# A change to a kernel

A Trainium2 kernel in Tile. Each change is traced through the code before it is run; then its result is given, and at the end why.

## The inputs

The reference program's inputs, by name, type and shape:

~~~text
x: float32 [6250, 128]
src: int32 [206250]
dst: int32 [206250]
edge_attr_48: float32 [206250, 48]
L0_gnn_w_self: float32 [128, 128]
L0_gnn_w_neigh: float32 [128, 128]
L0_gnn_b_neigh: float32 [128]
L1_gnn_Wl: float32 [128, 128]
L1_gnn_bl: float32 [128]
L1_gnn_Wr: float32 [128, 128]
L1_gnn_gn_weight: float32 [128]
L1_gnn_gn_bias: float32 [128]
L1_gnn_mean_scale: float32 [128]
L2_gnn_W: float32 [3, 128, 128]
L2_gnn_att_src: float32 [3, 4, 32]
L2_gnn_att_dst: float32 [3, 4, 32]
L2_gnn_bias: float32 [3, 128]
L3_gnn_u: float32 [64, 16]
L3_gnn_W1: float32 [288, 256]
L3_gnn_b1: float32 [256]
L3_gnn_W2: float32 [256, 128]
L3_gnn_b2: float32 [128]
~~~

## The kernel

This version passes the check below. Parts that the changes do not touch are left out, as marked.

~~~python
from contextlib import ExitStack
import numpy as np
import concourse.bass as bass
import concourse.tile as tile
from concourse import mybir
F32 = mybir.dt.float32
F16 = mybir.dt.float16
BF16 = mybir.dt.bfloat16
F8 = mybir.dt.float8e4
I32 = mybir.dt.int32
I8 = mybir.dt.int8
AF = mybir.ActivationFunctionType
OP = mybir.AluOpType
AX = mybir.AxisListType
PSUM = bass.MemoryType.PSUM
DRAM = bass.MemoryType.DRAM
N = 6250
E = 206250
D = 128
P = 128
NB = 49
NP = NB * P
LAST = N - (NB - 1) * P
NG = NP // 2
NT = 25
SR = 12891
BIGD = 8191
HS = 4096.0
EPS = 1e-5
CH = 512
NCH = 13
BT = 16
DE = 48
EP = 1612
PIECE = 72
HALO = 72
SPLIT = 2
NH = 4
HC = 32
HW = 136
NCHK = 32
RB = [(40, 9), (0, 8), (8, 8), (16, 8), (24, 8), (32, 8)]
LOS = 2048.0
AHEAD = 3.0
LATE = 6
ESR = 16.0
TR = 8192
BIG = 3.3e38
def widths(total, step):
    out = []
    o = 0
    while o < total:
        out.append((o, min(step, total - o)))
        o += step
    return out
class K:
    pass
class Load:
    def __init__(self):
        self.p = self.d = self.a = 0.0
    def step(self, p):
        self.p = max(self.p + p, self.d, self.a)
        self.d = max(self.d, self.p - AHEAD)
        self.a = max(self.a, self.p - AHEAD)
    def add(self, d=0.0, a=0.0):
        self.d += d
        self.a += a
    def pick(self, d, a):
        if self.a + a <= self.d + d:
            self.a += a
            return True
        self.d += d
        return False
def build(ctx, tc, a, out, dbg=None):
    nc = tc.nc
    k = K()
    k.nc, k.tc, k.a, k.out, k.dbg = nc, tc, a, out, dbg or {}
    k.const = ctx.enter_context(tc.tile_pool(name="const", bufs=1))
    k.dram = ctx.enter_context(tc.tile_pool(name="dram", bufs=1, space=DRAM))
    constants(k)
    nc_state(k)
    with ExitStack() as s:
        phase_a(k, s)
    with ExitStack() as s:
        gat(k, s)
    general(k)
    return k
def nc_state(k):
    c = k.const
    k.es = [c.tile([P, NH, NB], F32, name=f"es{i}") for i in range(2)]
    k.ed = [c.tile([P, NH, NB], F32, name=f"ed{i}") for i in range(2)]
    k.mh = [c.tile([P, NCHK, NH], F32, name=f"mh{i}") for i in range(2)]
    k.hd = [k.dram.tile([P, NH, NB, 33], F32, name=f"hd{i}") for i in range(3)]
    k.edr = [k.dram.tile([NH * NB, P], F32, name=f"edr{i}") for i in range(3)]
    k.he = k.dram.tile([2, P, NP], F32, name="he")
    k.x2d = k.dram.tile([P, NB, D], F32, name="x2d")
def constants(k):
    nc, c = k.nc, k.const
    k.identf = c.tile([P, P], F32, name="identf")
    with tc_pool(k, "cj", 1) as p:
        jp = p.tile([P, P], I32, name="jp")
        nc.gpsimd.iota(jp, pattern=[[1, P]], base=0, channel_multiplier=-1)
        nc.vector.tensor_scalar(k.identf, jp, 0.0, None, op0=OP.is_equal)
    k.ident16 = c.tile([P, P], F16, name="ident16")
    nc.vector.tensor_copy(k.ident16, k.identf)
    k.negid16 = c.tile([P, P], F16, name="negid16")
    nc.vector.tensor_scalar(k.negid16, k.identf, -1.0, None, op0=OP.mult)
    k.onesf = c.tile([P, P], F32, name="onesf")
    nc.gpsimd.memset(k.onesf, 1.0)
    k.mhalf = c.tile([P, 8], F32, name="mhalf")
    nc.gpsimd.memset(k.mhalf, -0.5)
    def weight(name, shape):
        t = c.tile(shape, F32, name="w_" + name)
        nc.sync.dma_start(t, k.a[name])
        return t
    def row(name, n):
        t = c.tile([P, n], F32, name="r_" + name)
        src = k.a[name]
        nc.sync.dma_start(t, bass.AP(tensor=src.tensor, offset=src.offset, ap=[[0, P], [1, n]]))
        return t
    k.w_self = weight("w_self", [P, P])
    k.w_neigh = weight("w_neigh", [P, P])
    k.wlT = weight("wlT", [P, P])
    k.wrT = weight("wrT", [P, P])
    k.b_neigh = row("b_neigh", P)
    k.bl = row("bl", P)
    k.mean_scale = row("mean_scale", P)
    k.gn_w = row("gn_w", P)
    k.gn_b = row("gn_b", P)
    k.gbias = [row(f"gbias{i}", P) for i in range(3)]
    k.w1 = c.tile([P, 3, 2, P], F32, name="w1")
    w1 = k.a["w1"].rearrange("k (m c) -> k m c", m=2)
    nc.sync.dma_start(k.w1[:, 0], w1[:P])
    nc.sync.dma_start(k.w1[:96, 1], w1[P:P + 96])
    nc.sync.dma_start(k.w1[:48, 2], w1[P + 96:P + 144])
    k.w2 = c.tile([P, 2, P], F32, name="w2")
    nc.sync.dma_start(k.w2, k.a["w2"].rearrange("(m k) c -> k m c", m=2))
    k.b2 = row("b2", P)
    k.hb = c.tile([P, 2], F32, name="hb")
    nc.sync.dma_start(k.hb, k.a["b1"].rearrange("(m p) -> p m", m=2))
    k.wext = []
    with ExitStack() as s:
        q = s.enter_context(tc_pool(k, "cq", 1))
        ps = s.enter_context(tc_pool(k, "cps", 1, space=PSUM))
        w1u = q.tile([16, 2, P], F32, name="w1u")
        nc.sync.dma_start(w1u, w1[P + 144:])
        u0 = q.tile([16, 1], F32, name="u0")
        nc.sync.dma_start(u0, k.a["u"][0:1, :].rearrange("a b -> b a"))
        up = ps.tile([P, 2], F32, name="up")
# ... lines 150 to 152 left out
        for i in range(3):
            w = c.tile([P, HW], F32, name=f"wext{i}")
            wv = w[:, :NH * 33].rearrange("p (h c) -> p h c", c=33)
            nc.sync.dma_start(wv[:, :, :HC], k.a[f"gw{i}"].rearrange("p (h c) -> p h c", c=HC))
            wt = q.tile([P, P], F32, name=f"wt{i}")
            nc.sync.dma_start(wt, k.a[f"gwT{i}"])
            at = q.tile([P, 2 * NH], F32, name=f"att{i}")
            nc.sync.dma_start(at, k.a[f"att{i}"])
            wp = ps.tile([P, 2 * NH], F32, name="wp")
# ... lines 162 to 165 left out
def layer_norm(k, pool, x, nblk, scale, write):
    nc = k.nc
    st = pool.tile([P, nblk, 6], F32, name="ln_st")
    mv = pool.tile([P, nblk, 2], F32, name="ln_mv")
# ... lines 170 to 173 left out
    rs = pool.tile([P, nblk], F32, name="ln_rs")
    nb = pool.tile([P, nblk], F32, name="ln_nb")
# ... lines 176 to 182 left out
def phase_a(k, s):
    nc, tc, a = k.nc, k.tc, k.a
    k.keep = s.enter_context(tc.tile_pool(name="keep", bufs=1))
    keep = k.keep
    xx = k.xx = keep.tile([P, NB, D], F32, name="xx")
    h1 = k.h1 = keep.tile([P, NB, 2, D], F16, name="h1")
    base1 = k.base1 = keep.tile([P, NB, D], F32, name="base1")
# ... lines 190 to 193 left out
    for r in range(6):
        w = 1024 if r < 5 else 1152
        k.adram.append(k.dram.tile([NB, P, w], F8, name=f"adram{r}"))
    with ExitStack() as sa:
        wa = sa.enter_context(tc.tile_pool(name="wa", bufs=1))
        h0 = wa.tile([P, NB, 2, D], F16, name="h0")
        wk = sa.enter_context(tc_pool(k, "wk", 1, side="right"))
        keysT = wk.tile([P, NT, 2, P], F16, name="keysT")
        rdeg = k.const.tile([P, NB], F32, name="rdeg")
# ... lines 203 to 210 left out
def prep_edges(k, s, keysT):
    nc, tc, a = k.nc, k.tc, k.a
    q = s.enter_context(tc.tile_pool(name="pe1", bufs=1))
    q2 = s.enter_context(tc.tile_pool(name="pe2", bufs=2))
    ps = s.enter_context(tc.tile_pool(name="peps", bufs=2, space=PSUM))
    smp = q.tile([P, 13, 16], I32, name="smp")
    nc.scalar.dma_start(smp, a["samples"])
    smf = q.tile([P, 13, 16], F32, name="smf")
    nc.vector.tensor_copy(smf, smp)
    rhs = q.tile([P, 13, 9], F16, name="rhs")
    nc.gpsimd.memset(rhs[:, :, 0:1], 1.0)
    nc.vector.tensor_tensor(rhs[:, :, 1:9], smf[:, :, 0:8], smf[:, :, 8:16], op=OP.subtract)
    half = q.tile([P, 13, 1], I32, name="half")
    nc.vector.tensor_scalar(half, smp[:, :, 0:1], 1, None, op0=OP.logical_shift_right)
    halff = q.tile([P, 13], F32, name="halff")
    nc.vector.tensor_scalar(halff, half[:, :, 0], -1568.0, None, op0=OP.add)
    iog = q.tile([P, NG], F16, name="iog")
    nc.gpsimd.iota(iog, pattern=[[1, NG]], base=-1568, channel_multiplier=0, allow_small_or_imprecise_dtypes=True)
    cps = ps.tile([P, NT, 9], F32, name="cps")
    for cb in range(13):
        cmp = q2.tile([P, NG], F16, name="cmp")
# ... lines 232 to 236 left out
    g2 = q.tile([P, NT], F32, name="g2")
    nc.gpsimd.iota(g2, pattern=[[256, NT]], base=0, channel_multiplier=2, allow_small_or_imprecise_dtypes=True)
    cnt = q.tile([P, NT, 9], F32, name="cnt")
# ... lines 240 to 242 left out
    lt = q.tile([P, NT, 8], F32, name="lt")
    nc.vector.tensor_tensor(lt, cnt[:, :, 1:9], g2[:, :, None].to_broadcast([P, NT, 8]), op=OP.is_lt)
    r0 = q.tile([P, NT], F32, name="r0")
# ... lines 246 to 249 left out
    r0i = q.tile([P, NT], I32, name="r0i")
    nc.vector.tensor_copy(r0i, r0)
    cn = q.tile([P, NT, 3], F32, name="cn")
    for o, w in widths(NT, 5):
        win = q2.tile([P, 5, 2, P], I32, name="win")
# ... lines 255 to 259 left out
        dl = q2.tile([P, 5, P], F32, name="dl")[:, :w]
        nc.vector.tensor_tensor(dl, win[:, :w, 0, :], g2[:, o:o + w, None].to_broadcast(sh), op=OP.subtract)
        for j in range(3):
            lj = q2.tile([P, 5, P], F16, name="lj")[:, :w]
# ... lines 264 to 266 left out
        inv = q2.tile([P, 5, P], F32, name="inv")[:, :w]
        nc.vector.scalar_tensor_tensor(inv, dl, -1.0, dl, op0=OP.add, op1=OP.mult)
        nc.vector.scalar_tensor_tensor(dl, inv, 128.0, dl, op0=OP.mult, op1=OP.add)
        si = q2.tile([P, 5, P], I32, name="si")[:, :w]
        nc.vector.tensor_scalar(si, win[:, :w, 1, :], 7, None, op0=OP.logical_shift_right)
        rk = q2.tile([P, 5, P], F16, name="rk")[:, :w]
        nc.vector.scalar_tensor_tensor(rk, si, 2.0, dl, op0=OP.mult, op1=OP.add)
        si2 = q2.tile([P, 5, P], I32, name="si2")[:, :w]
        nc.vector.tensor_scalar(si2, win[:, :w, 1, :], 127, None, op0=OP.bitwise_and)
        sp = q2.tile([P, 5, P], F16, name="sp")[:, :w]
        nc.vector.tensor_copy(sp, si2)
        for i in range(w):
            tp = ps.tile([P, 2, P], F16, name="tp")
# ... lines 280 to 282 left out
    st = q.tile([P, 2, 2, NT], F32, name="st")
# ... lines 284 to 286 left out
    jq = q.tile([P, 64, 2], F32, name="jq")
    nc.gpsimd.iota(jq, pattern=[[-1, 64], [0, 2]], base=0, channel_multiplier=1, allow_small_or_imprecise_dtypes=True)
    sel = q.tile([P, 2, 2, P], F32, name="sel")
# ... lines 290 to 294 left out
    nd = ps.tile([P, 2, 2, NT], F32, name="nd")
# ... lines 296 to 299 left out
    deg = k.const.tile([P, 50], F32, name="deg")
    end = k.const.tile([P, 50], F32, name="end")
# ... lines 302 to 307 left out
    k.rdegs = k.const.tile([P, NB], F32, name="rdegs")
    nc.vector.tensor_scalar(k.rdegs, k.rdeg, 1.0 / HS, None, op0=OP.mult)
    bad = k.bad = k.const.tile([P, 8], F32, name="bad")
    nc.vector.memset(bad, 0.0)
    f1 = q.tile([P, NT], F32, name="f1")
    f2 = q.tile([P, NT], F32, name="f2")
# ... lines 314 to 319 left out
    f3 = q.tile([P, 50], F32, name="f3")
    nc.vector.tensor_scalar(f3, deg, float(HALO), None, op0=OP.is_gt)
    nc.vector.tensor_reduce(bad[:, 6:7], f3, axis=AX.X, op=OP.max)
def split(k, pool, hs, hl, n):
    nc = k.nc
    nc.scalar.copy(hl[:, :, 0, :], hs)
    nc.vector.tensor_tensor(hl[:, :, 1, :], hs, hl[:, :, 0, :], op=OP.subtract)
def prep_l0(k, s, h0):
    nc, tc = k.nc, k.tc
    q = s.enter_context(tc.tile_pool(name="pl", bufs=2))
    ps = s.enter_context(tc.tile_pool(name="plps", bufs=2, space=PSUM))
    for o, w in widths(NB, 4):
        hs = q.tile([P, 4, D], F32, name="hs")
        def write(b, rs, nb):
            nc.scalar.activation(hs[:, b, :], k.xx[:, o + b, :], AF.Relu, bias=nb, scale=rs)
        layer_norm(k, q, k.xx[:, o:o + w, :], w, HS, write)
        split(k, q, hs[:, :w, :], h0[:, o:o + w, :, :], w)
        run(self_term(k, q, ps, hs, w, k.w_self, k.b_neigh, k.xx[:, o:o + w, :], k.xx[:, o:o + w, :]))
def self_term(k, q, ps, hs, w, wt, bias, add, dst):
    nc = k.nc
    tp = ps.tile([P, 4, P], F32, name="tps")
# ... lines 341 to 343 left out
    hT = q.tile([P, 4, P], F32, name="hT")
    nc.scalar.mul(hT[:, :w, :], tp[:, :w, :], 1.0 / HS)
    yield
    mp = ps.tile([P, 4, P], F32, name="mps")
# ... lines 348 to 350 left out
    if add is None:
        nc.vector.tensor_tensor(dst, mp[:, :w, :], bias[:, None, :].to_broadcast([P, w, P]), op=OP.add)
    else:
        nc.gpsimd.tensor_tensor(add, add, bias[:, None, :].to_broadcast([P, w, P]), op=OP.add)
        nc.vector.tensor_tensor(dst, mp[:, :w, :], add, op=OP.add)
def aggregate(k, ag, a_t, h, o, b0, w):
    nc = k.nc
    cols = slice(b0 * P, (b0 + w) * P)
    for sb in range(NB):
        for i in range(2):
            nc.tensor.matmul(ag[:, cols], h[:, sb, i, :], a_t[:, sb, cols], start=(sb == 0 and i == 0), stop=False,
                             skip_group_check=True)
            if (2 * sb + i) * w % 4 == 0:
                yield
    for b in range(b0, b0 + w):
        for i in range(2):
            nc.tensor.matmul(ag[:, b * P:(b + 1) * P], h[:, o + b, i, :], k.negid16, start=False,
                             stop=(b == b0 + w - 1 and i == 1), skip_group_check=True)
    yield
class Work:
    def __init__(self):
        self.q = []
    def add(self, steps):
        self.q.append(steps)
    def run(self, n=None):
        while self.q and n != 0:
            if next(self.q[0], self) is self:
                self.q.pop(0)
            else:
                n = None if n is None else n - 1
def run(steps, n=None):
    while steps is not None and n != 0:
        if next(steps, steps) is steps:
            return
        n = None if n is None else n - 1
def build_a(k, s, keysT, h0):
    nc, tc = k.nc, k.tc
    c1 = s.enter_context(tc.tile_pool(name="ba1", bufs=1, side="right"))
    ap = s.enter_context(tc.tile_pool(name="baA", bufs=2))
    oh = s.enter_context(tc.tile_pool(name="baO", bufs=2, side="right"))
    q = s.enter_context(tc.tile_pool(name="baQ", bufs=1))
    pm = s.enter_context(tc.tile_pool(name="baM", bufs=2, space=PSUM))
    pg = s.enter_context(tc.tile_pool(name="baG", bufs=2, space=PSUM))
    pp = s.enter_context(tc.tile_pool(name="baP", bufs=1, space=PSUM))
    io = c1.tile([P, P, BT], F16, name="io")
    nc.gpsimd.iota(io, pattern=[[1, P], [0, BT]], base=0, channel_multiplier=0, allow_small_or_imprecise_dtypes=True)
    def onehots(c, at, wb, work, each, ready=None):
        for u in range(wb * 4):
            t, g0 = divmod(c * 256 + u * BT, P)
            L = oh.tile([P, P, BT], F16, name="L")
            R = oh.tile([P, 98, BT], F16, name="R")
            nc.vector.tensor_tensor(R, io[:, :98, :], keysT[:, t, 0, None, g0:g0 + BT].to_broadcast([P, 98, BT]),
                                    op=OP.is_equal)
            nc.vector.tensor_tensor(L, io, keysT[:, t, 1, None, g0:g0 + BT].to_broadcast([P, P, BT]),
                                    op=OP.is_equal)
            for v in range(2):
                M = pm.tile([P, 8, P], F32, name="M")
                for g in range(8):
                    nc.tensor.matmul(M[:, g, :98], L[:, :, v * 8 + g], R[:, :, v * 8 + g], start=True, stop=True,
                                     skip_group_check=True)
                col = u * 32 + v * 16
                nc.scalar.activation(at[:, :, col:col + 16].rearrange("p s (g j) -> p s g j", j=2),
                                     M[:, :, :98].rearrange("p g (s j) -> p s g j", j=2), AF.Copy, saturate=True)
                work.run(each)
            if u % 4 == 3:
                b = u // 4
                blk = at[:, 4 * c + b, b * P:(b + 1) * P]
                nc.vector.tensor_tensor(blk, blk, k.ident16, op=OP.add, saturate=False)
                if ready:
                    ready(b)
        r, h = (c // 2, c % 2) if c < 12 else (5, 2)
        nc.sync.dma_start(k.adram[r][:, :, h * CH:h * CH + wb * P].rearrange("s p w -> p s w"), at[:, :, :wb * P])
        if "A" in k.dbg:
            nc.sync.dma_start(k.dbg["A"][:, :, c * CH:c * CH + wb * P].rearrange("s p w -> p s w"), at[:, :, :wb * P])
    def finish(o, ag, wb):
        agT = q.tile([P, CH], F32, name="agT")
        nc.scalar.copy(agT[:, :wb * P], ag[:, :wb * P])
        yield
        mp = pp.tile([P, 4, P], F32, name="mps")
        for b in range(wb):
            nc.tensor.matmul(mp[:, b, :], agT[:, b * P:(b + 1) * P], k.w_neigh, start=True, stop=True)
        yield
        for b in range(wb):
            nc.vector.scalar_tensor_tensor(k.xx[:, o + b, :], mp[:, b, :], k.rdegs[:, o + b:o + b + 1],
                                           k.xx[:, o + b, :], op0=OP.mult, op1=OP.add)
        yield
        hs = q.tile([P, 4, D], F32, name="hs")
        def write(b, rs, nb):
            nc.scalar.activation(hs[:, b, :], k.xx[:, o + b, :], AF.Relu, bias=nb, scale=rs)
        layer_norm(k, q, k.xx[:, o:o + wb, :], wb, HS, write)
        if "x1" in k.dbg:
            nc.sync.dma_start(k.dbg["x1"][:, o:o + wb, :], k.xx[:, o:o + wb, :])
        yield
        split(k, q, hs[:, :wb, :], k.h1[:, o:o + wb, :, :], wb)
        yield
        yield from self_term(k, q, pp, hs, wb, k.wrT, k.bl, None, k.base1[:, o:o + wb, :])
        nc.vector.scalar_tensor_tensor(k.xx[:, o:o + wb, :], hs[:, :wb, :], 1.0 / HS, k.xx[:, o:o + wb, :],
                                       op0=OP.mult, op1=OP.add)
    work = Work()
    order = [NCH - 1] + list(range(NCH - 1))
    for n, c in enumerate(order):
        wb = min(4, NB - 4 * c)
        at = ap.tile([P, NB, CH], F8, name="at")
        last = n >= NCH - SPLIT
        ag = [pg.tile([P, CH], F32, name="ag") for _ in range(2 if last else 1)]
        def ready(b):
            if last:
                work.add(aggregate(k, ag[b // 3], at, h0, 4 * c, b, 1))
                if b >= 2:
                    o, w = (0, 3) if b == 2 else (3, 1)
                    work.add(finish(4 * c + o, ag[b // 3][:, o * P:], w))
            elif b % 2 or wb == 1:
                w = min(wb, 2)
                work.add(aggregate(k, ag[0], at, h0, 4 * c, b + 1 - w, w))
                if b == wb - 1:
                    work.add(finish(4 * c, ag[0], wb))
        onehots(c, at, wb, work, 2 if last else 2, ready)
    work.run()
def edge_scans(k, s):
    nc, a = k.nc, k.a
    q1 = s.enter_context(tc_pool(k, "es1", 1, side="right"))
    q3 = s.enter_context(tc_pool(k, "es3", 3, side="right"))
    q2 = s.enter_context(tc_pool(k, "es2", 2, side="right"))
    k.esum = k.dram.tile([P, EP, DE], F32, name="esum")
    k.emax = k.dram.tile([P, EP, DE], F32, name="emax")
    pieces = [(o - HALO, w) for o, w in widths(HALO + EP, PIECE)]
    assert pieces[1][0] == 0
    W = PIECE + 1
    fs = q1.tile([P, len(pieces), W], BF16, name="fs")
    fx = q1.tile([P, len(pieces), W], BF16, name="fx")
    src = a["edge_attr"]
    def load(i):
        o, n = pieces[i]
        mx = q3.tile([P, W, DE], F32, name="mx")
        nc.gpsimd.dma_start(mx[:, 1:n + 1, :].rearrange("p n f -> p (n f)"),
                            bass.AP(tensor=src.tensor, offset=src.offset + (o + HALO) * DE,
                                    ap=[[EP * DE, P], [1, n * DE]]))
        return mx
    def flags():
        n1 = HALO + EP + 1
        seq = q2.tile([P, W, DE], F32, name="sm").rearrange("p n f -> p (n f)")[:, :n1].bitcast(I32)
        nc.sync.dma_start(seq, a["dseq"])
        lt = q2.tile([P, W, DE], F32, name="sm").rearrange("p n f -> p (n f)")[:, :n1 - 1]
        nc.vector.tensor_tensor(lt, seq[:, 1:], seq[:, :-1], op=OP.is_lt)
        nc.vector.tensor_reduce(k.bad[:, 1:2], lt, axis=AX.X, op=OP.max)
        nc.vector.memset(fs, 0.0)
        m = (len(pieces) - 1) * PIECE
        nc.vector.tensor_tensor(fs[:, :len(pieces) - 1, 1:], seq[:, 1:m + 1].rearrange("p (i n) -> p i n", n=PIECE),
                                seq[:, :m].rearrange("p (i n) -> p i n", n=PIECE), op=OP.is_equal)
        n = pieces[-1][1]
        nc.vector.tensor_tensor(fs[:, len(pieces) - 1, 1:n + 1], seq[:, m + 1:m + n + 1], seq[:, m:m + n], op=OP.is_equal)
        nc.vector.tensor_scalar(fx, fs, 2.0, -1.0, op0=OP.mult, op1=OP.add)
        nc.vector.tensor_scalar(fx, fx, BIG, None, op0=OP.mult)
    nxt = load(0)
    flags()
    yield
    psm = pmx = None
    for i, (o, n) in enumerate(pieces):
        mx = nxt
        if i + 1 < len(pieces):
            nxt = load(i + 1)
        sm = q2.tile([P, W, DE], F32, name="sm")
        for t, prev, c0, f, op0, op1 in ((sm, psm, 0.0, fs, OP.mult, OP.add), (mx, pmx, -BIG, fx, OP.min, OP.max)):
            if prev is None:
                nc.vector.memset(mx[:, 0, :], c0)
            else:
                nc.vector.tensor_copy(mx[:, 0, :], prev)
            for c in range(DE):
                nc.vector.tensor_tensor_scan(t[:, :n + 1, c], f[:, i, :n + 1], mx[:, :n + 1, c], c0, op0=op0, op1=op1)
                if c % 4 == 3:
                    yield
            if o >= 0:
                nc.gpsimd.dma_start((k.esum if t is sm else k.emax)[:, o:o + n, :], t[:, 1:n + 1, :])
        psm, pmx = sm[:, n, :], mx[:, n, :]
        yield
def tc_pool(k, name, bufs, **kw):
    return k.tc.tile_pool(name=name, bufs=bufs, **kw)
def phase_b(k, s):
    pp = s.enter_context(tc_pool(k, "bP", 2, space=PSUM))
    p1 = s.enter_context(tc_pool(k, "bS", 1, space=PSUM))
    sums = p1.tile([P, 4, P], F32, name="sums")
    sqs = p1.tile([P, 4, P], F32, name="sqs")
    qs = s.enter_context(tc_pool(k, "bsh", 1))
    k.shift = qs.tile([P, P], F32, name="shift")
    scans = edge_scans(k, s)
    run(scans, 1)
    with ExitStack() as s1:
        second_layer(k, s1, pp, sums, sqs, scans)
    q = s.enter_context(tc_pool(k, "bN", 2))
    q1 = s.enter_context(tc_pool(k, "bN1", 1))
    pg = s.enter_context(tc_pool(k, "bNP", 4, space=PSUM))
    graph_norm(k, q1, q, pg, sums, sqs, scans)
    run(scans)
def second_layer(k, s, pp, sums, sqs, scans):
    nc = k.nc
    ap = s.enter_context(tc_pool(k, "bA", 6))
    q = s.enter_context(tc_pool(k, "bQ", 2))
    pg = s.enter_context(tc_pool(k, "bG", 2, space=PSUM))
    q1 = s.enter_context(tc_pool(k, "bQ1", 1))
    m8 = q1.tile([P, 1], F32, name="m8")
    nc.vector.memset(m8, -8.0)
    over = q1.tile([P, NCH * 7], F32, name="over")
    f = k.base1
    for c in range(NCH):
        wb = min(4, NB - 4 * c)
        o = 4 * c
        r, h = (c // 2, c % 2) if c < 12 else (5, 2)
        ag = pg.tile([P, CH], F32, name="ag")
        for t in range(7):
            at = ap.tile([P, 7, CH], F8, name="at")
            nc.sync.dma_start(at[:, :, :wb * P],
                              k.adram[r][7 * t:7 * t + 7, :, h * CH:h * CH + wb * P].rearrange("s p w -> p s w"))
            junk = q1.tile([P, 7, CH], F8, name="junk")
            nc.scalar.activation(junk[:, :, :wb * P], at[:, :, :wb * P], AF.Relu, bias=m8,
                                 accum_out=over[:, c * 7 + t:c * 7 + t + 1], saturate=False)
            for i in range(7):
                for v in range(2):
# ... lines 568 to 574 left out
        agT = q.tile([P, CH], F32, name="agT")
        nc.scalar.copy(agT[:, :wb * P], ag[:, :wb * P])
        mp = pp.tile([P, 4, P], F32, name="mps")
# ... lines 578 to 584 left out
        if c == 0:
            m0 = pp.tile([P, 4, P], F32, name="mps")
# ... lines 587 to 589 left out
        df = q.tile([P, 4, P], F32, name="df")
        nc.gpsimd.tensor_tensor(df[:, :wb, :], fv, k.shift[:, None, :].to_broadcast([P, wb, P]), op=OP.subtract)
        nc.scalar.activation(df[:, :wb, :], df[:, :wb, :], AF.Square)
        for acc, t in ((sums, fv), (sqs, df[:, :wb, :])):
            if wb == 4:
                nc.tensor.matmul(acc, k.onesf, t, start=(c == 0), stop=False, skip_group_check=True)
            else:
                nc.tensor.matmul(acc[:, 0, :], k.onesf[:LAST, :], t[:LAST, 0, :], start=False, stop=True,
                                 skip_group_check=True)
    nc.vector.tensor_reduce(k.bad[:, 2:3], over, axis=AX.X, op=OP.max)
def graph_norm(k, q1, q, pp, sums, sqs, scans):
    nc = k.nc
    f = k.base1
    def row(name):
        return q1.tile([P, P], F32, name=name)
# ... lines 605 to 624 left out
    mv = q1.tile([P, NB, 2], F32, name="mv")
    rs = q1.tile([P, NB], F32, name="rs")
    nb = q1.tile([P, NB], F32, name="nb")
    def one(o, w):
        bc = [P, w, P]
        x = k.xx[:, o:o + w, :]
        nc.gpsimd.tensor_tensor(f[:, o:o + w, :], f[:, o:o + w, :], va[:, None, :].to_broadcast(bc), op=OP.mult)
        nc.vector.tensor_tensor(x, x, t[:, None, :].to_broadcast(bc), op=OP.add)
        nc.vector.tensor_tensor(x, x, f[:, o:o + w, :], op=OP.add)
        nc.sync.dma_start(k.x2d[:, o:o + w, :], x)
        st = q.tile([P, 3, 6], F32, name="ln_st")
        for b in range(w):
            nc.vector.bn_stats(st[:, b, :], x[:, b, :])
        for b in range(w):
            nc.vector.bn_aggr(mv[:, o + b, :], st[:, b, :])
    def two(o, w):
        r = rs[:, o:o + w]
        nc.gpsimd.tensor_scalar(r, mv[:, o:o + w, 1], EPS, None, op0=OP.add)
        nc.gpsimd.tensor_tensor(r, r, k.mhalf[:, :w], op=OP.pow)
    def three(o, w, chunk):
        nc.vector.scalar_tensor_tensor(nb[:, o:o + w], mv[:, o:o + w, 0], -1.0, rs[:, o:o + w], op0=OP.mult, op1=OP.mult)
        hs = q.tile([P, 3, D], F32, name="hs2")
        for b in range(w):
            nc.scalar.activation(hs[:, b, :], k.xx[:, o + b, :], AF.Relu, bias=nb[:, o + b:o + b + 1],
                                 scale=rs[:, o + b:o + b + 1])
        return project(k, q, pp, hs, o, w, 0, chunk)
# ... lines 651 to 671 left out
def project(k, q, ps, hs, o, w, layer, chunk):
    nc = k.nc
    tp = ps.tile([P, 4, P], F32, name="mps")
    hT = q.tile([P, 3, P], F32, name="phT")
# ... lines 676 to 682 left out
    mp = ps.tile([P, 4, P], F32, name="mps").rearrange("p a b -> p (a b)")[:, :3 * HW].rearrange(
# ... lines 684 to 687 left out
    hc = q.tile([P, 3, HW], F32, name="phc")
# ... lines 689 to 714 left out
def layer_terms(k, pools, layer):
# ... lines 716 to 720 left out
    st = c.tile([P, 3 * NH], F32, name="st")
    nc.vector.tensor_reduce(st[:, 0:NH], es, axis=AX.X, op=OP.max)
    nc.vector.tensor_reduce(st[:, 2 * NH:], k.mh[j][:, :k.nchunk, :].rearrange("p c h -> p h c"), axis=AX.X, op=OP.max)
    v.nes = c.tile([P, NH, NB], F32, name="nes")
    nc.vector.tensor_scalar(v.nes, es, -1.0, None, op0=OP.mult)
    nc.vector.tensor_reduce(st[:, NH:2 * NH], v.nes, axis=AX.X, op=OP.max)
    t1 = pools.ps.tile([P, 4, P], F32, name="mps")
    nc.tensor.transpose(t1[:12, 0, :], st, k.identf)
    mx = c.tile([12, 1], F32, name="mx12")
    nc.vector.tensor_reduce(mx, t1[:12, 0, :], axis=AX.X, op=OP.max)
    dg = c.tile([12, 12], F32, name="dg")
    nc.vector.tensor_scalar(dg, k.identf[:12, :12], mx, None, op0=OP.mult)
    nc.tensor.matmul(t1[:, 1, :12], k.onesf[:12, :], dg, start=True, stop=True)
    mb = c.tile([P, 12], F32, name="mb")
# ... lines 735 to 737 left out
    rg = c.tile([P, NH], F32, name="rg")
# ... lines 739 to 741 left out
    cc = c.tile([P, NH], F32, name="cc")
# ... lines 743 to 745 left out
    M = mb[:, 0:NH, None].to_broadcast(bc)
    cb = cc[:, :, None].to_broadcast(bc)
    tm = c.tile([P, NH, NB], F32, name="tm")
    v.EF = c.tile([P, 2, NH, NB], F32, name="EF")
    E, F = v.EF[:, 0], v.EF[:, 1]
    v.eb = c.tile([P, NH, NB], F32, name="eb")
    v.fb = c.tile([P, NH, NB], F32, name="fb")
# ... lines 753 to 757 left out
    for u in range(2):
        t2 = pools.ps.tile([P, 4, P], F32, name="mps")
        nc.tensor.transpose(t2[:98, 0, :], ed.rearrange("p h b -> p (h b)")[:, u * 98:u * 98 + 98], k.identf)
        er = c.tile([98, P], F32, name="er")
        nc.scalar.copy(er, t2[:98, 0, :])
        nc.sync.dma_start(k.edr[layer][u * 98:u * 98 + 98, :], er)
    z = c.tile([P, NH, NB], F32, name="z")
# ... lines 765 to 770 left out
def source_load(k, q, layer, v, h):
    hc = q.tile([P, NB, 33], F32, name="hc")
    k.nc.sync.dma_start(hc, k.hd[layer][:, h, :, :])
    k.nc.vector.tensor_copy(hc[:, :, HC], v.hx[:, h:h + 1].to_broadcast([P, NB]))
    return hc
def source_terms(k, q, v, hc, x, h, t):
    nc = k.nc
    sh = [P, 7, 2, 33]
    vt = q.tile(sh, F32, name="vt")
    nc.vector.tensor_tensor(vt, hc[:, 7 * t:7 * t + 7, None, :].to_broadcast(sh),
                            v.EF[:, :, h, 7 * t:7 * t + 7].rearrange("p e b -> p b e")[:, :, :, None].to_broadcast(sh),
                            op=OP.mult)
    xv = x[:, h].rearrange("p b e l c -> p (b e) l c")
    vt = vt.rearrange("p b e c -> p (b e) c")
    nc.scalar.mul(xv[:, :, 0, :], vt, 1.0 / LOS)
    nc.vector.scalar_tensor_tensor(xv[:, :, 1, :], xv[:, :, 0, :], -LOS, vt, op0=OP.mult, op1=OP.add)
    k.load.add(1.1, 0.57)
def gat_layer(k, pools, layer):
    nc = k.nc
    v = layer_terms(k, pools, layer)
    X = [pools.X.tile([P, NH, 7, 2, 2, 33], F16, name=f"X{t}") for t in range(7)]
    with ExitStack() as s:
        q = s.enter_context(tc_pool(k, "gq", 1))
        q2 = s.enter_context(tc_pool(k, "gq2", 2)) if layer < 2 else None
        qx = pools.q
        k.chunk = 0
        load = k.load = Load()
        side = done = None
        extra = edge_part(k, s, pools) if layer == 0 else None
        q3 = s.enter_context(tc_pool(k, "gq3", 2)) if layer == 2 else None
        for r, (b0, nb) in enumerate(RB):
            first, last = r == 0, r == len(RB) - 1
            W = nb * P
            ad = k.adram[b0 // 8]
            A = []
            for t in range(7):
                at = pools.A.tile([P, 7, 9 * P], F8, name="at")
                nc.sync.dma_start(at[:, :, :W], ad[7 * t:7 * t + 7].rearrange("s p w -> p s w"))
                A.append(at)
            U = q.tile([P, 9, NH, 2, 33], F32, name="U")
            T = q.tile([P, 9, NH, 33], F32, name="T")
            o = q.tile([P, 9, P], F32, name="o")[:, :nb]
            if first:
                tf = (x for h in range(NH) for x in leaky_head(k, pools, A, X, T, nb, h))
                units, over = NH * (NB + LATE + 1), NH * NB
            else:
                tf = leaky_part(k, pools, A, X, T, nb)
                units, over = nb * NB + 2 * LATE + 1, (NH - 1) * NB - 8 if last else NH * NB
            every = 8 if layer < 2 else 7
            for h in range(NH):
                if last and h == NH - 1:
                    run(side)
                    run(tf)
# ... lines 824 to 828 left out
                eb = pools.ed.tile([P, 9 * P], F32, name="edb")[:, :W]
# ... lines 830 to 833 left out
                for sb in range(NB):
# ... lines 835 to 841 left out
                    m = pools.m.tile([P, 9 * P], I8, name="m")[:, :W]
                    if load.pick(0.13 + W * 5.2e-4, 0.187 + W * 8.33e-4):
                        nc.scalar.activation(m, eb, AF.Sign, bias=nes, scale=-1.0)
                    else:
                        nc.vector.tensor_scalar(m, eb, nes, -1.0, op0=OP.is_gt, op1=OP.mult)
                    G = pools.G.tile([P, 9 * P], F8, name="G")[:, :W]
# ... lines 848 to 856 left out
                    n0 = h * NB + sb
                    lag = 3 if first else 0
                    if lag <= n0 < over:
                        run(tf, units * (n0 + 1) // over - units * n0 // over)
# ... lines 861 to 867 left out
            run(side)
            if last:
                evacuate(k, *done)
                run(combine(k, q, layer, v, b0, nb, U, T, o, NH - 1, NH))
                side = None
            else:
                side = combine(k, q, layer, v, b0, nb, U, T, o, 0, NH)
            if layer < 2:
                after = forward(k, q2, pools.ps, o, b0, nb, layer + 1)
            else:
                after = mlp(k, pools, q3, q, o, b0, nb)
            side = (x for g in (side, after) if g for x in g)
        run(side)
        run(extra)
def evacuate(k, U, hp, h, nb):
    nc = k.nc
    for g in range(3):
        n = min(3, nb - 3 * g)
        pv = hp[g][:, :n * 132].rearrange("p (b e l c) -> p b e l c", e=2, l=2, c=33)
        uv = U[:, 3 * g:3 * g + n, h, :, :]
        nc.scalar.mul(uv, pv[:, :, :, 1, :], 1.0 / LOS)
        nc.vector.tensor_tensor(uv, uv, pv[:, :, :, 0, :], op=OP.add)
        k.load.add(0.3, 0.36)
def bank(pools):
    return pools.ps.tile([P, 4, P], F32, name="mps").rearrange("p a b -> p (a b)")
def forward(k, q, ps, o, b0, nb, layer):
    for x, w in widths(nb, 3):
        yield from project(k, q, ps, o[:, x:x + w, :], b0 + x, w, layer, k.chunk)
        k.chunk += 1
# ... lines 897 to 917 left out
    def finish(b, tp):
        pv = tp.rearrange("p h (l c) -> p h l c", l=2)
        nc.scalar.mul(T[:, b, :, :], pv[:, :, 1, :], 1.0 / LOS)
        nc.vector.tensor_tensor(T[:, b, :, :], T[:, b, :, :], pv[:, :, 0, :], op=OP.add)
        k.load.add(0.25, 0.3)
# ... lines 923 to 937 left out
def combine(k, q, layer, v, b0, nb, U, T, o, h0, h1):
# ... lines 939 to 941 left out
    UE, UF = U[:, :nb, h0:h1, 0, :], U[:, :nb, h0:h1, 1, :]
    sh = [P, nb, n, 33]
    def tgt(e):
        return e[:, h0:h1, b0:b0 + nb].rearrange("p h b -> p b h")[:, :, :, None].to_broadcast(sh)
# ... lines 946 to 957 left out
    rd = q.tile([P, 9, NH], F32, name="rd")[:, :nb, :n]
# ... lines 959 to 968 left out
    e = q.tile([P, 9, P], F32, name="e")[:, :nb, :n * HC]
# ... lines 970 to 981 left out
def edge_part(k, s, pools):
# ... lines 983 to 985 left out
    idf = q1.tile([P, NB], F32, name="idf")
    nc.vector.tensor_scalar(idf, k.end[:, :NB], -1.0, 0.0, op0=OP.add, op1=OP.max)
    idi = q1.tile([P, NB], I32, name="idi")
    nc.vector.tensor_copy(idi, idf)
    has = q1.tile([P, NB], F32, name="has")
# ... lines 991 to 993 left out
    for o, w in widths(NB, 4):
        f1 = q1.tile([96, 4, P], F32, name="f1")
        f2 = q1.tile([48, 4, P], F32, name="f2")
        for b in range(w):
            g = q.tile([P, 3, DE], F32, name="g")
# ... lines 999 to 1005 left out
            tp = pools.ps.tile([P, 4, P], F32, name="mps")
# ... lines 1007 to 1012 left out
        for m in range(2):
            hp = pools.ps.tile([P, 4, P], F32, name="mps")
# ... lines 1015 to 1017 left out
            he = q.tile([P, 4, P], F32, name="he")
# ... lines 1019 to 1021 left out
def mlp(k, pools, q, q1, ov, b0, nb):
    nc = k.nc
    x2 = q1.tile([P, 9, P], F32, name="e")[:, :nb]
# ... lines 1025 to 1027 left out
    for o, w in widths(nb, 4):
        x3 = ov[:, o:o + w, :]
        hs = q.tile([P, 4, P], F32, name="h3")
        def write(b, rs, nb_):
            nc.scalar.activation(hs[:, b, :], x3[:, b, :], AF.Relu, bias=nb_, scale=rs)
# ... lines 1033 to 1035 left out
        tp = pools.ps.tile([P, 4, P], F32, name="mps")
# ... lines 1037 to 1039 left out
        hT = q.tile([P, 4, P], F32, name="h3T")
# ... lines 1041 to 1046 left out
        hid = q.tile([P, 2, 4, P], F32, name="hid")
        nc.sync.dma_start(hid[:, :, :w, :].rearrange("p m b n -> p m (b n)"),
                          k.he[:, :, (b0 + o) * P:(b0 + o + w) * P].rearrange("m p n -> p m n"))
        hp = [pools.ps.tile([P, 4, P], F32, name="mps") for _ in range(2)]
# ... lines 1051 to 1058 left out
        op = pools.ps.tile([P, 4, P], F32, name="mps")
# ... lines 1060 to 1063 left out
        y = q.tile([P, 4, P], F32, name="h3")
# ... lines 1065 to 1074 left out
def general(k):
    nc, tc = k.nc, k.tc
    with ExitStack() as s:
        q = s.enter_context(tc_pool(k, "fl", 1))
        ps = s.enter_context(tc_pool(k, "flp", 1, space=PSUM))
        b1 = q.tile([P, 1], F32, name="b1")
        nc.vector.tensor_reduce(b1, k.bad, axis=AX.X, op=OP.max)
        tp = ps.tile([1, P], F32, name="tp")
        nc.tensor.transpose(tp, b1, k.identf)
        b2 = q.tile([1, 1], F32, name="b2_")
        nc.vector.tensor_reduce(b2, tp, axis=AX.X, op=OP.max)
        nc.vector.tensor_scalar(b2, b2, 0.0, None, op0=OP.is_gt)
        bi = q.tile([1, 1], I32, name="bi")
# ... lines 1088 to 1092 left out
class General:
    def __init__(self, k, s):
        self.k, self.nc, self.tc = k, k.nc, k.tc
        self.q1 = s.enter_context(tc_pool(k, "ge1", 1))
        self.q = s.enter_context(tc_pool(k, "ge2", 2))
        self.ps = s.enter_context(tc_pool(k, "geP", 1, space=PSUM))
        self.z = self.q1.tile([P, HW], F32, name="gz")
        self.nc.vector.memset(self.z, 0.0)
        d = k.dram
        self.t = {n: d.tile([TR if n in ("agg", "dm", "s", "es", "em") else NP, w], F32, name="t_" + n) for n, w in
                  (("h", 132), ("agg", 132), ("x", D), ("f", D), ("he", HW), ("dm", 8), ("s", 132),
                   ("es", DE), ("em", DE), ("o", D))}
    def blocks(self, body, n=NB):
        with self.tc.For_i(0, n, 1) as i:
            body(lambda t: t[bass.ds(i * P, P), :])
    def zero(self, name, value=None):
        w = self.t[name].shape[1]
        if value is not None:
            z = self.q1.tile([P, HW], F32, name="gv")
            self.nc.vector.memset(z, value)
        else:
            z = self.z
        self.blocks(lambda at: self.nc.sync.dma_start(at(self.t[name]), z[:, :w]), TR // P)
    def load(self, src, w, name):
        t = self.q.tile([P, w], F32, name="l_" + name)
        self.nc.sync.dma_start(t, src)
        return t
    def norm(self, x, name):
        h = self.q.tile([P, 1, D], F32, name="n_" + name)
        def write(b, rs, nb):
            self.nc.scalar.activation(h[:, b, :], x, AF.Relu, bias=nb, scale=rs)
        layer_norm(self.k, self.q, x[:, None, :], 1, 1.0, write)
        return h[:, 0, :]
    def turn(self, x, w=P):
        tp = self.ps.tile([P, P], F32, name="gtp")
        self.nc.tensor.transpose(tp[:w, :], x, self.k.identf)
        t = self.q.tile([P, P], F32, name="gturn")
        self.nc.vector.tensor_copy(t[:w, :], tp[:w, :])
        return t
    def store_h(self, at, h):
        nc = self.nc
        r = self.q.tile([P, 132], F32, name="hrow")
        nc.vector.memset(r[:, D:], 1.0)
        nc.vector.tensor_copy(r[:, :D], h)
        nc.sync.dma_start(at(self.t["h"]), r)
    def edges(self, body):
        nc, k = self.nc, self.k
        win = k.a["windows"].rearrange("r (s p) -> r s p", s=2)
        with self.tc.For_i(0, EP, 1) as i:
            ix = self.q.tile([P, 2], I32, name="ix")
            for j in range(2):
                nc.sync.dma_start(ix[:, j:j + 1], win[bass.ds(i * 8, 1), j, :].rearrange("a p -> p a"))
            df = self.q.tile([P, 1], F32, name="df")
            nc.vector.tensor_copy(df, ix[:, 0:1])
            tp = self.ps.tile([P, P], F32, name="gtp")
            nc.tensor.transpose(tp, df.to_broadcast([P, P]), k.identf)
            S = self.q.tile([P, P], F32, name="S")
            nc.vector.tensor_scalar(S, tp, df, None, op0=OP.is_equal)
            body(i, ix[:, 0:1], ix[:, 1:2], S)
    def gather(self, name, ix):
        t = self.q.tile([P, self.t[name].shape[1]], F32, name="g_" + name)
        self.nc.gpsimd.indirect_dma_start(out=t, out_offset=None, in_=self.t[name],
                                          in_offset=bass.IndirectOffsetOnAxis(ap=ix, axis=0))
        return t
    def scatter(self, name, ix, t):
        self.nc.gpsimd.indirect_dma_start(out=self.t[name], out_offset=bass.IndirectOffsetOnAxis(ap=ix, axis=0),
                                          in_=t, in_offset=None)
    def add_rows(self, name, di, S, v):
        w = self.t[name].shape[1]
        cp = self.ps.tile([P, HW], F32, name="cp")
        self.nc.tensor.matmul(cp[:, :w], S, v, start=True, stop=True)
        old = self.gather(name, di)
        self.nc.vector.tensor_tensor(old, old, cp[:, :w], op=OP.add)
        self.scatter(name, di, old)
    def max_cols(self, S, v, w):
        nc = self.nc
        neg = self.q.tile([P, P], F32, name="neg")
        nc.vector.tensor_scalar(neg, S, -1.0, BIG, op0=OP.add, op1=OP.mult)
        r = self.q.tile([P, w], F32, name="mxr")
        for f in range(w):
            tp = self.ps.tile([P, P], F32, name="gtp")
            nc.tensor.transpose(tp, v[:, f:f + 1].to_broadcast([P, P]), self.k.identf)
            t = self.q.tile([P, P], F32, name="mxt")
# ... lines 1176 to 1179 left out
    def sum_h(self):
        self.zero("agg")
        self.edges(lambda i, di, si, S: self.add_rows("agg", di, S, self.gather("h", si)))
    def neighbours(self, at):
        nc = self.nc
        g = self.load(at(self.t["agg"]), 132, "agg")
        rc = self.q.tile([P, 1], F32, name="rc")
        nc.vector.tensor_scalar(rc, g[:, D:D + 1], 1.0, None, op0=OP.max)
        nc.vector.reciprocal(rc, rc)
        nc.vector.tensor_scalar(g[:, :D], g[:, :D], rc, None, op0=OP.mult)
        return g, rc
    def two(self, h, wh, g, wg, bias):
        nc = self.nc
        mp = self.ps.tile([P, P], F32, name="gmp")
        hT = self.turn(h)
        nc.tensor.matmul(mp, hT, wh, start=True, stop=False)
        gT = self.turn(g)
        nc.tensor.matmul(mp, gT, wg, start=False, stop=True)
        y = self.q.tile([P, P], F32, name="two")
        nc.vector.tensor_tensor(y, mp, bias, op=OP.add)
        return y
    def col_sum(self, acc, t, at):
        nc = self.nc
        va = self.load(at(self.k.a["valid"]), 1, "valid")
        nc.vector.tensor_scalar(t, t, va, None, op0=OP.mult)
        mp = self.ps.tile([P, P], F32, name="gmp")
        nc.tensor.matmul(mp, self.k.onesf, t, start=True, stop=True)
        nc.vector.tensor_tensor(acc, acc, mp, op=OP.add)
    def heads(self, at, x, layer):
        nc = self.nc
        xT = self.turn(x)
        mp = self.ps.tile([P, HW], F32, name="cp")
        nc.tensor.matmul(mp, xT, self.k.wext[layer], start=True, stop=True)
        he = self.q.tile([P, HW], F32, name="herow")
        nc.vector.tensor_copy(he, mp)
        nc.sync.dma_start(at(self.t["he"]), he)
        dm = self.q.tile([P, 8], F32, name="dmrow")
        nc.vector.tensor_copy(dm[:, :NH], he[:, 132:])
        self.score(dm[:, NH:], he, dm)
        nc.sync.dma_start(at(self.t["dm"]), dm)
    def score(self, out, he, dm):
        nc = self.nc
        e = self.q.tile([P, NH], F32, name="score")
        nc.vector.tensor_tensor(e, he[:, :132].rearrange("p (h c) -> p h c", c=33)[:, :, HC], dm[:, :NH], op=OP.add)
        nc.vector.scalar_tensor_tensor(out, e, 0.2, e, op0=OP.mult, op1=OP.max)
    def weigh(self, he, dm):
        nc = self.nc
        p = self.q.tile([P, NH], F32, name="pw")
        self.score(p, he, dm)
        nc.vector.tensor_tensor(p, p, dm[:, NH:], op=OP.subtract)
        nc.scalar.activation(p, p, AF.Exp)
        v = self.q.tile([P, 132], F32, name="vw")
        vv = v.rearrange("p (h c) -> p h c", c=33)
        nc.vector.tensor_tensor(vv, he[:, :132].rearrange("p (h c) -> p h c", c=33),
                                p[:, :, None].to_broadcast([P, NH, 33]), op=OP.mult)
        nc.vector.tensor_copy(vv[:, :, HC], p)
        return v
    def go(self):
        k, nc, q1, q, t = self.k, self.nc, self.q1, self.q, self.t
        a = k.a
        acc = q1.tile([P, P], F32, name="gacc")
        acc2 = q1.tile([P, P], F32, name="gacc2")
        half = q1.tile([P, P], F32, name="ghalf")
# ... lines 1243 to 1247 left out
        def first(at):
            x = self.load(at(a["x"]), D, "x")
            g, _ = self.neighbours(at)
            y = self.two(self.norm(x, "h"), k.w_self, g[:, :D], k.w_neigh, k.b_neigh)
            nc.vector.tensor_tensor(y, y, x, op=OP.add)
            nc.sync.dma_start(at(t["x"]), y)
            self.store_h(at, self.norm(y, "h1"))
        self.blocks(first)
        self.sum_h()
        def second(at):
            h = self.load(at(t["h"]), 132, "h")
            g, _ = self.neighbours(at)
            f = self.two(h[:, :D], k.wrT, g[:, :D], k.wlT, k.bl)
            nc.scalar.activation(f, f, AF.Gelu)
            nc.sync.dma_start(at(t["f"]), f)
            f2 = q.tile([P, P], F32, name="f2")
            nc.vector.tensor_copy(f2, f)
            self.col_sum(acc, f2, at)
        self.blocks(second)
        nc.vector.scalar_tensor_tensor(acc, acc, 1.0 / N, k.mean_scale, op0=OP.mult, op1=OP.mult)
        def third(at):
            f = self.load(at(t["f"]), D, "f")
            nc.vector.tensor_tensor(f, f, acc, op=OP.subtract)
            f2 = q.tile([P, P], F32, name="f2")
            nc.vector.tensor_tensor(f2, f, f, op=OP.mult)
            self.col_sum(acc2, f2, at)
# ... lines 1274 to 1278 left out
        def fourth(at):
            f = self.load(at(t["f"]), D, "f")
            x = self.load(at(t["x"]), D, "x")
            h = self.load(at(t["h"]), 132, "h")
            nc.vector.tensor_tensor(f, f, acc, op=OP.subtract)
            nc.vector.tensor_tensor(f, f, acc2, op=OP.mult)
            nc.vector.tensor_tensor(f, f, k.gn_b, op=OP.add)
            nc.vector.tensor_tensor(f, f, h[:, :D], op=OP.add)
            nc.vector.tensor_tensor(f, f, x, op=OP.add)
            nc.sync.dma_start(at(t["x"]), f)
            self.heads(at, self.norm(f, "h"), 0)
# ... lines 1290 to 1294 left out
        def edge_rows(i, di, si, S):
            v = q.tile([P, DE], F32, name="ev")
            nc.sync.dma_start(v, a["edge_attr"][bass.ds(i * P + HALO, P), :])
            self.add_rows("es", di, S, v)
            r = self.max_cols(S, v, DE)
            old = self.gather("em", di)
            nc.vector.tensor_tensor(old, old, r, op=OP.max)
            self.scatter("em", di, old)
        self.edges(edge_rows)
        self.blocks(self.last)
        nc.sync.dma_start(k.out, t["o"][:N, :])
    def attention(self, layer):
        nc, q, t = self.nc, self.q, self.t
        def maxima(i, di, si, S):
            he = self.gather("he", si)
            dm = self.gather("dm", di)
            e = q.tile([P, NH], F32, name="esc")
            self.score(e, he, dm)
            r = self.max_cols(S, e, NH)
            nc.vector.tensor_tensor(dm[:, NH:], dm[:, NH:], r, op=OP.max)
            self.scatter("dm", di, dm)
        self.edges(maxima)
        self.zero("s")
        def loops(at):
            he = self.load(at(t["he"]), HW, "he")
            dm = self.load(at(t["dm"]), 8, "dm")
            nc.sync.dma_start(at(t["s"]), self.weigh(he, dm))
        self.blocks(loops)
        def sums(i, di, si, S):
            self.add_rows("s", di, S, self.weigh(self.gather("he", si), self.gather("dm", di)))
        self.edges(sums)
        def finish(at):
            s = self.load(at(t["s"]), 132, "s").rearrange("p (h c) -> p h c", c=33)
            r = q.tile([P, NH], F32, name="rs")
            nc.vector.reciprocal(r, s[:, :, HC])
            o = q.tile([P, D], F32, name="go")
            nc.vector.tensor_tensor(o.rearrange("p (h c) -> p h c", c=HC), s[:, :, :HC],
                                    r[:, :, None].to_broadcast([P, NH, HC]), op=OP.mult)
            nc.vector.tensor_tensor(o, o, self.k.gbias[layer], op=OP.add)
            e = q.tile([P, D], F32, name="ge")
            nc.vector.tensor_scalar(e, o, 0.0, None, op0=OP.min)
            nc.scalar.activation(e, e, AF.Exp)
            nc.vector.tensor_scalar(o, o, 0.0, -1.0, op0=OP.max, op1=OP.add)
            nc.vector.tensor_tensor(o, o, e, op=OP.add)
            if layer < 2:
                self.heads(at, o, layer + 1)
            else:
                x = self.load(at(t["x"]), D, "x")
                nc.vector.tensor_tensor(x, x, o, op=OP.add)
                nc.sync.dma_start(at(t["x"]), x)
        self.blocks(finish)
    def last(self, at):
# ... lines 1347 to 1350 left out
        has = q.tile([P, 1], F32, name="has_")
        nc.vector.tensor_scalar(has, g[:, D:D + 1], 1.0, None, op0=OP.min)
        v = q.tile([P, 3, DE], F32, name="v3")
# ... lines 1354 to 1358 left out
        f1 = q.tile([96, P], F32, name="f1_")
        f2 = q.tile([48, P], F32, name="f2_")
        nc.vector.tensor_copy(f1, self.turn(v[:, :2, :].rearrange("p a b -> p (a b)"), 96)[:96, :])
        nc.vector.tensor_copy(f2, self.turn(v[:, 2, :], 48)[:48, :])
        op = self.ps.tile([P, P], F32, name="gop")
        for m in range(2):
            hp = self.ps.tile([P, P], F32, name="gmp")
# ... lines 1366 to 1368 left out
            hid = q.tile([P, P], F32, name="hid_")
            nc.scalar.activation(hid, hp, AF.Relu, bias=k.hb[:, m:m + 1])
            nc.tensor.matmul(op, hid, k.w2[:, m, :], start=(m == 0), stop=(m == 1))
        y = q.tile([P, P], F32, name="gy")
# ... lines 1373 to 1400 left out
        at = np.zeros((NH, HC, 2, NH), np.float32)
# ... lines 1402 to 1417 left out
def kernel(**inputs):
# ... lines 1419 to 1422 left out
    for name, v in layout(inputs).items():
        arrays["in_" + name] = v
        args[name] = nc.dram_tensor("in_" + name, v.shape, mybir.dt.from_np(v.dtype), kind="ExternalInput").ap()
    out = nc.dram_tensor("out_0", (N, D), F32, kind="ExternalOutput").ap()
# ... lines 1427 to 1432 left out
~~~

## The check

Each version is built for the chip and then run in the instruction-level simulator with its race detector on. The run must end, and the outputs must be finite and agree with the reference within bounds. A version can fail by a data race, a semaphore race, a deadlock, NaN or inf, wrong values, a read of memory that it has not written, or a refusal by the build. The simulator fills memory that was never written with NaN and refuses most reads of bytes that still belong to an earlier tile. Tile gives a tile its slot at its first write; tiles of one tag take their slots in the order in which the code first writes them, while other ready work may be reordered; a deadlock over slots is found when the kernel is built. The race detector takes semaphore waits and drains, with what follows from them, as order. Queue order serves between TensorE's matmuls and transposes, except in the row-tile case below; on another engine it does not order a compute instruction's write after an earlier compute instruction's read, whatever the distance. It also counts as data races, when nothing orders them, two engines on one PSUM bank and 32-partition quadrant, reads included; two matmuls from different row tiles of one tiling mode into one bank and quadrant; and two Pool instructions in which different Q7 cores both read or both write the same 16 partitions, the cores being counted from each operand's start partition. A wait on an engine's compute instruction covers its earlier compute instructions. Most reads of SBUF or PSUM bytes last written under another tensor's name are refused, padding included.

## Change 1, to the kernel above

~~~diff
--- before.py
+++ after.py
@@ -34,7 +34,7 @@
 EP = 1612
 PIECE = 72
 HALO = 72
-SPLIT = 2
+SPLIT = 1
 NH = 4
 HC = 32
 HW = 136
@@ -464,7 +464,7 @@
                 work.add(aggregate(k, ag[0], at, h0, 4 * c, b + 1 - w, w))
                 if b == wb - 1:
                     work.add(finish(4 * c, ag[0], wb))
-        onehots(c, at, wb, work, 2 if last else 2, ready)
+        onehots(c, at, wb, work, 2 if n < 8 else 3, ready)
     work.run()
 def edge_scans(k, s):
     nc, a = k.nc, k.a
~~~

### Trace

1. Hunk one: `SPLIT` 2 → 1. Its printed use is `last = n >= NCH - SPLIT`, which picks one or two `ag` tiles (PSUM pool `baG`, bufs=2) and the branch of `ready`. Hunk two: the `each` argument of `onehots` becomes 2 for n < 8 and 3 afterwards. It sets how many generator steps `work.run(each)` issues between M evacuations. It touches the issue order of reads of `at` (bufs=2), `ag`, and the bufs=1 tags of `baQ` and `baP`. No shape changes.

2. Trips affected by `SPLIT`. `order` is [12, 0, ..., 11], so n=11 is c=10 and n=12 is c=11. Before, both were `last`; now only n=12 is (12 >= 12). Trip n=11 has wb=4 and takes the `elif b % 2` branch. At b=1, w=2 gives b0=0; at b=3, b0=2; then `finish(40, ag[0], 4)`. One `ag` is created and `ag[b // 3]` is not evaluated there, so no index error arises.

3. Does n=11 read columns of `at` before they are written? `ready(b)` runs at u=4b+3. At u=7, `col` has reached 7*32+16=240 and its 16 columns end at 256, so cols 0:256 are written. The diagonal adds for b=0 and b=1 precede the call. At u=15 the columns reach 512. The generators are added only after those writes, so the RAW edges to the aggregates exist. Closed by `if u % 4 == 3` standing after the v loop.

4. PSUM bits at n=11. The b0=0 group starts with `start=(sb == 0 and i == 0)` on columns 0:256, then b0=2 starts on 256:512 of the same bank. The Trainium skill's PSUM page says a first matmul clears bits over the whole bank in the quadrants it writes, leaving data alone. Can the second start hit an open group? `Work.run` drains `self.q[0]` before the next entry, so the first group, its `negid16` matmuls included, is already issued. TensorE matmuls complete in program order, and both groups write one tile, so their order is kept. Its sums survive and nothing later accumulates into columns 0:256.

5. n=12. b=0,1,2 write columns 0:384 of `ag[0]`; b=3 writes 384:512 of `ag[1]`. `finish(44, ag[0][:, 0:], 3)` reads 384 columns; `finish(47, ag[1][:, 384:], 1)` reads 128. All are written under the same tile.

6. Closures: `ready` uses loop variables `c`, `at`, `ag`, `last`, `wb`. It is called inside the same trip's `onehots`, and the arguments of `aggregate` and `finish` bind at the call. A generator advanced during a later trip keeps its own `at` and `ag`.

7. Backlog. With w=2, `(2 * sb + i) * w % 4 == 0` holds at 49 even indices, plus the closing yield: 50 steps. `finish` has about 6 (parts of `self_term` are left out). A full chunk adds about 106 steps. At each=2, 32 calls remove 64. Chunk n=0 leaves about 32 steps and n=1 about 74; growth is then 42 a trip, to about 326 after n=7. Now each=3 removes 96, so growth is 10: about 366 after n=11. n=12 adds 4*26+12=116, leaving about 386. The old schedule reached about 452 after n=10 and more later. The new lag is shorter, and `work.run()` empties the queue.

8. Deadlock over slots? The lag spans more than three chunks while `at` has two slots, so the first write of `at` n+2 precedes in code some readers of `at` n. Those readers need `at` n, `h0` and an `ag` slot. For n=10, the `ag` slot comes from n=8, freed by that chunk's `agT` copy; `agT` has one slot, freed by an earlier `finish`. None of these needs a write of `at` n+2, and other ready work may pass the blocked ACT write. At the end `ag[0]` of n=12 takes n=10's slot and `ag[1]` takes n=11's. Their first writes are in that code order. The `at` of n=12 waits on n=10's aggregates and DMA, which depend only on earlier things. The wait graph points backward throughout.

9. `baQ`/`baP` single slots: `mps` is written first by `finish`, then by `self_term`. The FIFO never interleaves two finishes, so first-write order matches use order. `xx` and `h1` slices o:o+wb for n=11 are 40:44, disjoint from 44:47 and 47:48.

10. PSUM space: M takes 2 banks × 2, `ag` 2, `tps` and `mps` 1 each: 8, unchanged. An ACT copy of `ag` against PE writes is on one tile, which Tile serialises by bank; other tiles hold other banks.

11. Values: each output column receives the same sb/i products in the same order whether w is 1 or 2, and `finish` works per block. The numbers do not change.

12. Weighing: no fault is found. The riskiest access is n=12's `ag[1]` claiming the slot of n=11's now single four-block `ag`; the `nc.scalar.copy(agT...)` of that earlier `finish`, ahead in the FIFO, releases it. The forecast is a pass, with some doubt left for the builder's slot scheduling.

Verdict before the run: it passes the check (chance of passing: 91 in 100).

### Result

The version passed the check.

## Why change 1 passed

A near version read memory that it had not written, or went out of bounds:

~~~text
RuntimeError: Attempt to read data for sbuf tensor h1_174 (id: 46) accessed memory that's uninitialized
~~~

From that version to this one:

~~~diff
--- before.py
+++ after.py
@@ -35,5 +35,5 @@
 PIECE = 72
 HALO = 72
-SPLIT = 13
+SPLIT = 1
 NH = 4
 HC = 32
@@ -465,5 +465,5 @@
                 if b == wb - 1:
                     work.add(finish(4 * c, ag[0], wb))
-        onehots(c, at, wb, work, 2 if last else 2, ready)
+        onehots(c, at, wb, work, 2 if n < 8 else 3, ready)
     work.run()
 def edge_scans(k, s):
~~~

Chunk 12 is where `SPLIT` could break this most easily. It runs first (`order = [NCH - 1] + ...`) and has `wb = min(4, NB - 4 * c)` = 1. In the `if last` branch of `ready`, `finish` is added only under `if b >= 2`, which a one-block chunk never reaches. The `elif b % 2 or wb == 1` branch adds it at `if b == wb - 1`.

`last = n >= NCH - SPLIT` therefore decides. With `SPLIT = 1` it holds only for n = 12, which is c = 11 with four blocks: b = 2 adds `finish` for blocks 44 to 46 and b = 3 for block 47. Chunk 12 takes the `elif` and gets its `finish`. The passing `SPLIT = 2` kept n = 0 out as well.

The near version's `SPLIT = 13` makes n >= 0 true for every trip. Chunk 12 then gets an `aggregate` but no `finish`, so the printed `split(k, q, hs[:, :wb, :], k.h1[:, o:o + wb, :, :], wb)` never writes block 48 of `h1`. The message names `h1_174` as uninitialized. It does not name the block or the reader; block 48 is likely, and a likely reader is a second-layer matmul in left-out lines. The rule comes from the code and the message.

The changed `each` alters issue pace only; `work.run()` empties the queue.

On a chip. No chip run of this version is shown, and a pass in the simulator leaves that open.

The trace in hindsight. The forecast was right. Step 2 decided it by finding that only n = 12 is `last`; with step 5 this gives every four-block chunk its `finish`. It did not run n = 0, the one-block chunk, through `ready`, so the danger the near version exposes went unnamed. Recounted: 26 + 8 = 34 steps after n = 0, 78 after n = 1, 342 after n = 7, 390 after n = 11, 414 after n = 12. The count of about 6 in step 7 rested on left-out lines of `self_term`. The pass settles the slot-scheduling doubt of steps 8 and 12 for the build.

To carry over. When a constant moves the trip at which a loop switches branches, run the shortest trip (here one block, executed first) through both branches and check that each still queues the step that writes its output.
